# A change to a kernel

A Trainium2 kernel in raw Bass. Each change is traced through the code before it is run; then its result is given, and at the end why.

## The inputs

From the reference program:

~~~python
kernel_name = 'mk_seq_postln_d1_jaxref_r8_c759ae'
_drawn_inputs = setup_inputs
def setup_inputs(seed: int=0):
    np.random.seed(seed)
    _w = jnp.asarray
    def _L0_attn_setup():
        import jax, jax.numpy as jnp
        import numpy as np
        D_MODEL = 128
        N_HEADS = 16
        WINDOW = 32
        SEQ = 512
        BATCH = 1
        NEG_INF = -1e+30
        key = jax.random.key(seed)
        ks = jax.random.split(key, 5)
        scale = 0.02
        inp = {'x': jax.random.normal(ks[0], (BATCH, SEQ, D_MODEL), jnp.float32)}
        for i, name in enumerate(['Wq', 'Wk', 'Wv', 'Wo']):
            inp[name] = jax.random.normal(ks[1 + i], (D_MODEL, D_MODEL), jnp.float32) * scale
        for name in ['bq', 'bk', 'bv', 'bo']:
            inp[name] = jnp.zeros((D_MODEL,), jnp.float32)
        return inp
    _L0_attn_in = _L0_attn_setup()
    def _L0_ffn_setup():
        import jax, jax.numpy as jnp
        import numpy as np
        B, S, D, E, F, TOP_K = (4, 256, 128, 8, 512, 2)
        key = jax.random.key(seed)
        k0, k1, k2, k3 = jax.random.split(key, 4)
        init = lambda k, shape, fan: (jax.random.normal(k, shape, jnp.float32) / np.sqrt(fan)).astype(jnp.float32)
        return {'x': jax.random.normal(k0, (B, S, D), jnp.float32), 'gate_w': init(k1, (D, E), D), 'w1': init(k2, (E, D, F), D), 'b1': jnp.zeros((E, F), jnp.float32), 'w2': init(k3, (E, F, D), F), 'b2': jnp.zeros((E, D), jnp.float32)}
    _L0_ffn_in = _L0_ffn_setup()
    _d = {'L0_attn_x': _L0_attn_in['x'], 'L0_attn_Wq': _L0_attn_in['Wq'], 'L0_attn_bq': _L0_attn_in['bq'], 'L0_attn_Wk': _L0_attn_in['Wk'], 'L0_attn_bk': _L0_attn_in['bk'], 'L0_attn_Wv': _L0_attn_in['Wv'], 'L0_attn_bv': _L0_attn_in['bv'], 'L0_attn_Wo': _L0_attn_in['Wo'], 'L0_attn_bo': _L0_attn_in['bo'], 'L0_ffn_gate_w': _L0_ffn_in['gate_w'], 'L0_ffn_w1': _L0_ffn_in['w1'], 'L0_ffn_b1': _L0_ffn_in['b1'], 'L0_ffn_w2': _L0_ffn_in['w2'], 'L0_ffn_b2': _L0_ffn_in['b2']}
    _x0 = _d['L0_attn_x']
    _d['L0_attn_x'] = jax.random.normal(jax.random.fold_in(jax.random.key(seed), 1), (32, 256, 128), dtype=_x0.dtype)
    del _x0
    return _d
def setup_inputs(seed=0):
    import zlib
    import numpy as np
    out = dict(_drawn_inputs(seed))
    spreads = {'L0_attn_bq': (0.0, 0.8),
     'L0_attn_bk': (0.0, 0.8),
     'L0_attn_bv': (0.0, 0.1),
     'L0_attn_bo': (0.0, 0.1),
     'L0_ffn_b1': (0.0, 0.1),
     'L0_ffn_b2': (0.0, 0.1)}
    factors = {'L0_attn_Wq': 7.801, 'L0_attn_Wk': 7.443}
    for name, (base, spread) in spreads.items():
        noise = np.random.default_rng([zlib.crc32(name.encode()), seed]).standard_normal(out[name].shape)
        drawn = base * np.exp(spread * noise) if base else spread * noise
        out[name] = jnp.asarray(drawn.astype(out[name].dtype))
    for name, factor in factors.items():
        out[name] = (out[name] * factor).astype(out[name].dtype)
    return out
~~~

## The kernel

This version passes the check below. Parts that the changes do not touch are left out, as marked.

~~~python
import numpy as np
import concourse.bass as bass
from concourse import mybir
from contextlib import ExitStack
U32, I32 = mybir.dt.uint32, mybir.dt.int32
FP32, FP16, BF16 = mybir.dt.float32, mybir.dt.float16, mybir.dt.bfloat16
ALU = mybir.AluOpType
ACT = mybir.ActivationFunctionType
AX = mybir.AxisListType
P = 128
B, S, D = 32, 256, 128
H, HD, WINDOW = 16, 8, 32
TILES = B * S // P
TPB = S // P
NJ = P // WINDOW
KEYS = 2 * WINDOW
HALF = H // 2
UP = 64.0
# ... lines 19 to 21 left out
QT = 4
QUADS = TILES // QT
QS = QT * P
GH, GL = 8, 2
MR = 2 * WINDOW
KC = MR + 3 * GL * HD
VW = HD + 1
VC = 2 * 4 * VW
OC = 2 * VW
# ... lines 31 to 37 stand in the diff
ZEROED = 5
NE, F, TOPK = 8, 512, 2
TOKENS = B * S
NT = 256
NH = NT // P
FC = F // P
REGION = TOKENS + NT
SLOTS = TOKENS * TOPK // NT + NE - 1
ROW = 132
YW = D + NE
C_ID, C_E1 = 128, 129
NOWHERE = float((1 << 20) // TOKENS)
WUP = 256.0
# ... lines 51 to 57 stand in the diff
TAB_W = T_SLOT + 2 * SLOTS
def view(ap, dims, offset=0):
    return bass.AP(tensor=ap.tensor, offset=ap.offset + offset, ap=[ap.ap[0]] + dims)
def reach(eng, sem, n):
    if not isinstance(n, int) or n > 0:
        eng.wait_ge(sem, n)
# ... lines 64 to 67 left out
def ready(k):
    t0, size = BATCHES[k]
    return t0 + size + 2
def urgent(k):
# ... lines 72 to 79 stand in the diff
    ctx = ExitStack()
    with ctx:
        def sb(name, shape, dt=FP32):
            return ctx.enter_context(nc.sbuf_tensor(name, shape, dt))
        def sem(name):
            return ctx.enter_context(nc.semaphore(name))
        stage = sb("stage", [P, P])
        tab = sb("tab", [P, TAB_W])
        tri = sb("tri", [P, P], BF16)
        ones16 = sb("ones16", [P, P], BF16)
# ... lines 90 to 103 left out
        Y = sb("Y", [P, TILES, YW])
# ... lines 105 to 108 left out
        VB = sb("VB", [P, 2, 2, QT * NJ, VC])
# ... lines 110 to 114 left out
        def late(words, pattern, dt=FP32, **sizes):
            a = area[:, taken[0]:taken[0] + words]
            taken[0] += words
            return (a if dt == FP32 else a.bitcast(dt)).rearrange(pattern, **sizes)
        E = sb("E", [P, 2, H * KEYS])
# ... lines 120 to 129 left out
        rstd = sb("rstd", [P, TILES])
        vals = sb("vals", [P, TOPK, TILES])
        idx = sb("idx", [P, TOPK, 8])
# ... lines 133 to 142 stand in the diff
        padrow = sb("padrow", [P, NH, ROW])
        wall32 = sb("wall", [P, NE * W_ALL // 2])
        wall = wall32[:, :].bitcast(FP16).rearrange("p (e c) -> p e c", e=NE)
# ... lines 146 to 150 left out
        b2raw = sb("b2raw", [64, NE, D])
        ones2 = sb("ones2", [P, P], FP16)
# ... lines 153 to 161 left out
        past = sb("past", [P, NE, SLOTS])
        expert = sb("expert", [P, SLOTS])
        expert_i = sb("expert_i", [P, SLOTS], I32)
        start_f = sb("start_f", [P, 2, SLOTS])
        start_i = sb("start_i", [P, SLOTS], I32)
        wts = sb("wts", [P, TILES, TOPK])
# ... lines 168 to 182 stand in the diff
        zin = late(ZBUFS * TOPK * CH * D, "p (b k n d) -> p b k n d", b=ZBUFS, k=TOPK, n=CH)
        yout = late(YBUFS * CH * D, "p (b n d) -> p b n d", b=YBUFS, n=CH)
        st2 = late(MBUFS * CH * 6, "p (b n d) -> p b n d", b=MBUFS, n=CH)
        mv2 = late(MBUFS * CH * 2, "p (b n d) -> p b n d", b=MBUFS, n=CH)
        rstd2 = late(MBUFS * CH, "p (b n) -> p b n", b=MBUFS)
        var2 = late(MBUFS * CH, "p (b n) -> p b n", b=MBUFS)
        nmr2 = late(MBUFS * CH, "p (b n) -> p b n", b=MBUFS)
        pS = ctx.enter_context(nc.psum_tensor("pS", [P, 2, 512], FP32))
        pT = ctx.enter_context(nc.psum_tensor("pT", [P, 2, 512], FP32))
        pO = ctx.enter_context(nc.psum_tensor("pO", [P, 2, 512], FP32))
# ... lines 193 to 199 stand in the diff
        consts_in = sem("consts_in")
        masks_in = [sem("masks_in_even"), sem("masks_in_odd")]
        xT_in = [sem(f"xT_in_{n}") for n in range(3)]
# ... lines 203 to 242 left out
        route = sem("route")
        hot16_done = sem("hot16_done")
        carry_done = sem("carry_done")
        rank_full = sem("rank_full")
        rank_read = sem("rank_read")
# ... lines 248 to 258 left out
        count_full = sem("count_full")
# ... lines 260 to 265 left out
        xg_in = [sem(f"xg_in_{n}") for n in range(XBUFS)]
        xgT_full = sem("xgT_full")
        xh_done = sem("xh_done")
# ... lines 269 to 271 left out
        hh_done = sem("hh_done")
        hl_done = sem("hl_done")
        z_full = sem("z_full")
        z_done = sem("z_done")
        dstf_done = sem("dstf_done")
        dst_done = sem("dst_done")
        zs_out = [sem(f"zs_out_{n}") for n in range(ZROWS)]
# ... lines 279 to 296 left out
        def by_twos(eng, step, total):
# ... lines 298 to 301 left out
                for u in range(2):
                    step(i, u)
            for u in range(2):
# ... lines 305 to 311 stand in the diff
        @block.sync
        def _(sp):
            def load_x(g):
                if 0 <= g < QUADS:
                    reach(sp, proj_full, QT * (g - 2))
                    sp.dma_start(xT[:, g % 3, :], xT_in_dram[:, g * QS:(g + 1) * QS]).then_inc(xT_in[g % 3], 16)
                    sp.dma_start(Y[:, g * QT:(g + 1) * QT, 0:D], xt_dram[:, g * QT:(g + 1) * QT, :]).then_inc(y_in[g % 3], 16)
# ... lines 319 to 326 left out
            sp.dma_start(Wox[:, 0:D], wo).then_inc(consts_in, 16)
            sp.dma_start(Wg[:, :], gate_w).then_inc(consts_in, 16)
            sp.dma_start(tab[:, :], c_tab).then_inc(consts_in, 16)
# ... lines 330 to 353 left out
            sp.dma_start(KM_flat[0:MR, 1, :, :], view(c_kmask, [[0, H], [1, WINDOW + QS]])).then_inc(masks_in[1], 16)
            sp.dma_start(Q4[0:MR, 1, :, :], view(c_qhot, [[0, GH], [1, QS]])).then_inc(masks_in[1], 16)
# ... lines 356 to 359 left out
            sp.dma_start(xs[NE * REGION:NE * REGION + NT, :].rearrange("(n p) c -> p n c", p=P), padrow[:, :, :]).then_inc(tail_out, 16)
# ... lines 361 to 369 left out
            for e in range(0, NE, 2):
                row = sp.value_load(pad_i[0:1, e:e + 1], min_val=0, max_val=NE * REGION)
                sp.dma_start(xs[bass.ds(row, NT), :].rearrange("(n p) c -> p n c", p=P), padrow[:, :, :]).then_inc(pads_out, 16)
# ... lines 373 to 375 left out
            def load_rows(s):
                if in_steps(s):
                    row = sp.value_load(start_i[0:1, s:s + 1], min_val=0, max_val=NE * REGION)
                    reach(sp, dstf_done, s - XBUFS + 1)
                    sp.dma_start(xg[:, s % XBUFS, :, :], xs[bass.ds(row, NT), :].rearrange("(n p) c -> p n c", p=P)).then_inc(xg_in[s % XBUFS], 16)
            def load_weights(s):
                if in_steps(s):
                    e = sp.value_load(expert_i[0:1, s:s + 1], min_val=0, max_val=NE - 1)
                    reach(sp, z_full, s - WBUFS + 1)
                    sp.dma_start(wbuf32[:, s % WBUFS, :], wall_words[:, bass.ds(e, 1), :].rearrange("p a c -> p (a c)")).then_inc(wb_in[s % WBUFS], 16)
            load_weights(0)
            load_weights(1)
            for n in range(BODY):
# ... lines 389 to 398 stand in the diff
            zs_t = zs.rearrange("(k p t) d -> p k t d", k=TOPK, p=P)
            def load_chunk(c):
                if in_chunks(c):
# ... lines 402 to 415 left out
        def _(pool):
# ... lines 417 to 423 left out
            pool.memset(VB[:, :, :, :, :], 0.0).then_inc(vb_zero, 1)
            pool.wait_ge(vb_zero, 1)
            for b in range(2):
                pool.memset(view(VB[64 * b:64 * b + 64, 0, b, 0, :], [[2 * QT * NJ * VC, 2], [VW, QT * NJ * 8]], HD), 1.0).then_inc(vb_ones, 1)
# ... lines 428 to 431 left out
            def split_weights(e, n):
# ... lines 433 to 436 left out
                nc.gpsimd.tensor_tensor(up, raw, view(wup[:, :], [[0, F]]), ALU.mult).then_inc(w_up, 1)
# ... lines 438 to 445 left out
            def root_of(k):
                t0, size = BATCHES[k]
# ... lines 448 to 494 left out
        def _(act):
# ... lines 496 to 500 left out
            def split_of(s):
                g, part = s // QT + 1, s % QT
# ... lines 503 to 513 left out
                else:
# ... lines 515 to 518 left out
                    for b in range(2):
                        last = nc.scalar.copy(view(VB[64 * b:64 * b + 64, p, b, n * NJ, :], [[VW, 2 * NJ * 8], [1, HD]]),
# ... lines 521 to 525 left out
            def folded():
                act.wait_ge(setup_mm, 3)
                nc.scalar.copy(Wox[:, D:YW], pO[:, 1, 0:NE]).then_inc(setup_rd, 1)
            def biased():
                act.wait_ge(setup_mm, 4)
                nc.scalar.copy(bias[:, :], pT[:, 0, 0:YW]).then_inc(bias_done, 1)
            def probs(t):
                if live(t):
                    for a in range(2):
                        reach(act, probsT_full, 2 * t + a + 1)
                        reach(act, pv_full, 2 * (t - 1))
                        nc.scalar.copy(PT[:, t % 2, a, :, :].rearrange("p j q -> p (j q)"), pT[:, a, :]).then_inc(probsT_done, 1)
            def exps(t, a):
                if live(t):
                    reach(act, shifted, 2 * t + a + 1)
                    reach(act, probsT_full, 2 * (t - 1))
                    nc.scalar.activation(E[:, t % 2, a * 512:(a + 1) * 512], pS[:, a, :], ACT.Exp, scale=SCORE_SCALE).then_inc(exp_done, 1)
# ... lines 543 to 554 left out
            for e in range(1, NE, 2):
                row = act.value_load(pad_i[0:1, e:e + 1], min_val=0, max_val=NE * REGION)
                act.dma_start(xs[bass.ds(row, NT), :].rearrange("(n p) c -> p n c", p=P), padrow[:, :, :]).then_inc(pads_out, 16)
            act.wait_ge(diff_done, 1)
            nc.scalar.activation(wtmp[:, 1, :], wtmp[:, 0, :], ACT.Exp).then_inc(exp2_done, 1)
            act.wait_ge(exp2_done, 1)
            nc.scalar.activation(wtmp[:, 3, 0:1], wtmp[:, 1, 0:1], ACT.Gelu)
            act.wait_ge(table_done, 1)
# ... lines 563 to 576 stand in the diff
                    reach(act, hl_done, g - 1)
                    for half in range(2):
                        reach(act, h_full, 2 * g + half + 1)
                        for k in range(2):
                            c = 2 * half + k
                            last = nc.scalar.activation(G[:, w, c, :], bank[:, half, k * NT:(k + 1) * NT], ACT.Gelu, scale=1 / (UP * WUP),
                                                        bias=b1_now[:, g % WBUFS, c:c + 1])
                    last.then_inc(gelu_done, 1)
            expert_steps(expert)
            for c in range(CHUNKS + 2):
                if in_chunks(c):
                    u = c % ZBUFS
                    reach(act, z_in[u], 16 * (c // ZBUFS + 1))
                    for n in range(ZA):
                        last = nc.scalar.activation(zin[:, u, 0, n, :], zin[:, u, 0, n, :], ACT.Identity, scale=wts[:, c * CH + n, 0:1])
                    last.then_inc(z0a_done, 1)
                g = c - 2
                if in_chunks(g):
# ... lines 595 to 597 left out
                    for n in range(CH):
                        last = nc.scalar.activation(yout[:, w, n, :], total(g)[:, n * D:(n + 1) * D], ACT.Identity,
                                                    scale=rstd2[:, v, n:n + 1], bias=nmr2[:, v, n:n + 1])
                    last.then_inc(yout_done, 1)
        @block.vector
        def _(dve):
            nc.vector.memset(area[MR:P, :], 0.0).then_inc(km_zero, 1)
            nc.vector.memset(mean_w[:, :], 1.0 / D).then_inc(tables_cast, 1)
            nc.vector.memset(ones_f[:, :], 1.0)
            nc.vector.memset(ones16[:, :], 1.0).then_inc(tables_cast, 1)
            nc.vector.memset(carry[:, :, :], 0.0).then_inc(tables_cast, 1)
            def tables():
                dve.wait_ge(consts_in, 16 * 9)
                nc.vector.tensor_copy(ident16[:, :], ident[:, :]).then_inc(tables_cast, 1)
                nc.vector.tensor_copy(tri[:, :], stage[:, :]).then_inc(tables_cast, 1)
# ... lines 613 to 627 left out
            def chained(ins):
                routes[0] += 1
                ins.then_inc(route, 1)
                dve.wait_ge(route, routes[0])
# ... lines 632 to 636 left out
            def row_max(t, a):
                if live(t):
                    reach(dve, scores_full, 2 * t + a + 1)
                    with nc.allow_low_precision(reason="a shift that numerator and denominator share"):
                        nc.vector.tensor_reduce(out=nmax[:, t % 2, a * HALF:(a + 1) * HALF], in_=pS[:, a, :].rearrange("p (h k) -> p h k", k=KEYS),
                                                axis=AX.X, op=ALU.max, negate=True).then_inc(nmax_done, 1)
            def inverse(t):
                if live(t):
                    reach(dve, pv_full, 2 * (t + 1))
                    nc.vector.reciprocal(rec[:, t % 2, :], view(pO[:, t % 2, :], [[VW, 4 * NJ]], HD)).then_inc(rec_done, 1)
            def normalise(t):
                if live(t):
                    reach(dve, rec_done, t + 1)
                    nc.vector.tensor_tensor(O2[:, t % 2, :, :, :].rearrange("p a j (b d) -> p (a j b) d", d=HD),
                                            view(pO[:, t % 2, :], [[VW, 4 * NJ], [1, HD]]),
                                            view(rec[:, t % 2, :], [[1, 4 * NJ], [0, HD]]), ALU.mult).then_inc(norm_done, 1)
# ... lines 653 to 657 left out
            def split_low(s):
                g, part = s // QT + 1, s % QT
# ... lines 660 to 662 left out
                if part == 0:
                    reach(dve, k_hi, g + 1)
                    nc.vector.scalar_tensor_tensor(out=k_nat[:, p, 1, :], in0=pC[:, :], scalar=kb[:, :], in1=k_nat[:, p, 0, :],
                                                   op0=ALU.add, op1=ALU.subtract).then_inc(k_split, 1)
                elif part == 1:
                    reach(dve, q_hi, g + 1)
                    nc.vector.scalar_tensor_tensor(out=q_nat[:, p, 1, :], in0=pC[:, :], scalar=qb[:, :], in1=q_nat[:, p, 0, :],
                                                   op0=ALU.add, op1=ALU.subtract).then_inc(q_split, 1)
            def spread(t):
                if live(t):
                    reach(dve, r1_done, t + 1)
                    nc.vector.bn_stats(stats[:, t % 2, :], Y[:, t, 0:D]).then_inc(stats_done, 1)
            def moments(t):
                if live(t):
                    reach(dve, stats_done, t + 1)
                    nc.vector.bn_aggr(mv[:, t, :], stats[:, t % 2, :]).then_inc(mv_done, 1)
# ... lines 679 to 685 stand in the diff
                over = lambda column: view(column, [[1, size], [0, NE]])
                chained(nc.vector.tensor_reduce(out=vals[:, 0, t0:t0 + size], in_=logit, axis=AX.X, op=ALU.max))
# ... lines 688 to 721 stand in the diff
                for k in range(len(BATCHES)):
                    if ranked(k) + 1 == s:
                        reach(dve, rank_full, k + 1)
                residual(s - 3)
                for k in range(len(BATCHES)):
# ... lines 727 to 731 left out
                normalise(s - 2)
                row_max(s, 1)
                turn(s - 2)
# ... lines 735 to 747 stand in the diff
                            layer_norm(t, k)
                if s == FIRST:
                    tables()
# ... lines 751 to 761 left out
            dve.wait_ge(count_full, 1)
# ... lines 763 to 773 left out
            then(nc.vector.tensor_scalar(step_rows[:, :], nt[:, :], -float(NT), float(REGION), ALU.mult, ALU.add))
            then(nc.vector.tensor_tensor(past[:, :, :], past[:, :, :], view(step_rows[:, :], [[1, NE], [0, SLOTS]]), ALU.mult))
            then(nc.vector.tensor_reduce(out=start_f[:, 0, :], in_=past[:, :, :].rearrange("p e s -> p s e"), axis=AX.X, op=ALU.add))
            then(nc.vector.tensor_tensor(start_f[:, 1, :], start_f[:, 0, :], tab[:, T_SLOT + SLOTS:T_SLOT + 2 * SLOTS], ALU.add))
            nc.vector.tensor_scalar(start_i[:, :], start_f[:, 1, :], float(NE * REGION), None, ALU.min).then_inc(table_done, 1)
            then(nc.vector.tensor_tensor(wtmp[:, 3, :], vals[:, 1, :], vals[:, 0, :], ALU.subtract))
            nc.vector.tensor_tensor(wtmp[:, 0, :], wtmp[:, 3, :], rstd[:, :], ALU.mult).then_inc(diff_done, 1)
            dve.wait_ge(exp2_done, 1)
            then(nc.vector.tensor_scalar(wtmp[:, 2, :], wtmp[:, 1, :], 1.0, None, ALU.add))
            then(nc.vector.reciprocal(wts[:, :, 0], wtmp[:, 2, :]))
# ... lines 784 to 806 stand in the diff
                    nc.vector.tensor_scalar(dst[:, g % DBUFS, :], dst_f[:, w, :], float(TOKENS), None, ALU.mult).then_inc(dst_done, 1)
            expert_steps(expert_low)
            for c in range(CHUNKS + 2):
                if in_chunks(c):
                    u = c % ZBUFS
                    reach(dve, z_in[u], 16 * (c // ZBUFS + 1))
                    for n in range(ZA, CH):
                        last = nc.vector.tensor_scalar(zin[:, u, 0, n, :], zin[:, u, 0, n, :], wts[:, c * CH + n, 0:1], None, ALU.mult)
                    last.then_inc(z0b_done, 1)
                g = c - 1
                if in_chunks(g):
                    v = g % MBUFS
                    reach(dve, sum_full, g + 1)
                    for n in range(CH):
                        last = nc.vector.bn_stats(st2[:, v, n, :], total(g)[:, n * D:(n + 1) * D])
                    last.then_inc(st2_done, 1)
                    reach(dve, st2_done, g + 1)
                    reach(dve, nmr2_done, g - MBUFS + 1)
                    for n in range(CH):
                        last = nc.vector.bn_aggr(mv2[:, v, n, :], st2[:, v, n, :])
                    last.then_inc(mv2_done, 1)
                    reach(dve, mv2_done, g + 1)
                    reach(dve, rstd2_done, g - MBUFS + 1)
                    nc.vector.tensor_scalar(var2[:, v, :], mv2[:, v, :, 1], EPS, None, ALU.add).then_inc(var2_done, 1)
                g = c - 2
                if in_chunks(g):
# ... lines 833 to 835 left out
                    nc.vector.scalar_tensor_tensor(out=nmr2[:, v, :], in0=mv2[:, v, :, 0], scalar=-1.0, in1=rstd2[:, v, :],
                                                   op0=ALU.mult, op1=ALU.mult).then_inc(nmr2_done, 1)
        @block.tensor
        def _(pe):
            def projections(s):
                g, part = s // QT + 1, s % QT
# ... lines 842 to 852 left out
                else:
# ... lines 854 to 857 left out
                    for m in range(2 * NJ):
                        c = n * P + m * WINDOW
                        for b in range(2):
                            for half in range(1 if c else 2):
                                rows = slice(64 * b, 64 * b + 64) if c else slice(64 * b + 32 * half, 64 * b + 32 * half + 32)
                                keys = x_at[:, c - WINDOW:c + WINDOW] if c else x_at[:, 0:WINDOW]
                                last = nc.tensor.matmul(pC[rows, m * 64:(m + 1) * 64], keys, Wv[:, b * 64:(b + 1) * 64],
# ... lines 865 to 880 left out
            def scores(t, a):
                if live(t):
# ... lines 883 to 888 left out
                    for n in range(GH // 2):
                        gh = GH // 2 * a + n
                        for j in range(NJ):
                            c = (t % QT) * P + j * WINDOW
                            last = nc.tensor.matmul(pS[32 * j:32 * j + 32, a, n * GL * KEYS:(n + 1) * GL * KEYS], Q4[0:KC, g % 2, gh, c:c + WINDOW],
                                                    KM[0:KC, g % 2, :, gh, c:c + KEYS], start=n == 0, stop=True, skip_group_check=True)
                    last.then_inc(scores_full, 1)
            def turn_probs(t, a):
                if live(t):
                    reach(pe, exp_done, 2 * t + a + 1)
                    reach(pe, probsT_done, 2 * (t - 1) + a + 1)
                    for hp in range(4):
                        k = 4 * a + hp
                        last = nc.tensor.transpose(view(pT[:, a, :], [[P, NJ], [1, WINDOW]], hp * WINDOW), E[:, t % 2, k * P:(k + 1) * P], ident[:, :])
                    last.then_inc(probsT_full, 1)
            def shift(t, a):
                if live(t):
                    reach(pe, nmax_done, 2 * t + a + 1)
                    nc.tensor.matmul(pS[:, a, :], ident16[:, :], view(nmax[:, t % 2, a * HALF:(a + 1) * HALF], [[1, HALF], [0, KEYS]]),
                                     start=False, stop=True, skip_group_check=True).then_inc(shifted, 1)
            def weigh(t, a):
                if live(t):
# ... lines 911 to 914 left out
                    for j in range(NJ):
                        for hp in range(4):
                            values = view(VB[:, g % 2, 0, (t % QT) * NJ + j, :], [[NJ * QT * VC, 2], [1, VW]], (4 * a + hp) * VW)
                            last = nc.tensor.matmul(pO[32 * hp:32 * hp + 32, t % 2, (a * NJ + j) * OC:(a * NJ + j + 1) * OC],
                                                    PT[:, t % 2, a, j, hp * WINDOW:(hp + 1) * WINDOW], values, start=True, stop=True, skip_group_check=True)
                    last.then_inc(pv_full, 1)
            def project(t):
                if live(t):
# ... lines 923 to 925 left out
                    nc.tensor.matmul(m_out, attnT[:, t % 2, :], Wox[:, :], start=True, stop=False, skip_group_check=True)
                    nc.tensor.matmul(pM[:, D:YW], xT[:, g % 3, c:c + P], Wgc[:, :], start=False, stop=True, skip_group_check=True).then_inc(proj_full, 1)
            def rank(k):
                t0, size = BATCHES[k]
# ... lines 930 to 940 stand in the diff
                    centre()
                if s == FIRST + 3:
                    make_bias()
# ... lines 944 to 956 left out
                for k in range(len(BATCHES)):
                    if ranked(k) + 1 == s:
                        reach(pe, rank_read, k + 1)
                project(s - 2)
                for k in range(len(BATCHES)):
                    if ranked(k) == s:
                        if live(s - 2):
                            reach(pe, r1_done, s - 2)
# ... lines 965 to 971 stand in the diff
                    reach(pe, xg_in[s % XBUFS], 16 * (s // XBUFS + 1))
                    reach(pe, xl_done, s)
# ... lines 974 to 983 stand in the diff
                    reach(pe, gelu_done, g - 1)
                    for c in range(FC):
                        o = bank[:, c // 2, (c % 2) * NT:(c % 2 + 1) * NT]
                        for m, (part, xp) in enumerate(((0, xh), (0, xl), (1, xh))):
# ... lines 988 to 996 stand in the diff
                    for n in range(NH):
                        o = pO[:, u, n * D:(n + 1) * D]
# ... lines 999 to 1005 stand in the diff
            for c in range(CHUNKS):
                u = c % ZBUFS
                reach(pe, yout_done, c - 3)
                nc.tensor.matmul(total(c), ident[:, :], Y[:, c * CH:(c + 1) * CH, 0:D], start=True, stop=False)
# ... lines 1010 to 1014 left out
def constants():
# ... lines 1016 to 1027 left out
    tab = np.concatenate([(r * TILES + t[None]) / TOKENS, wide(e * REGION), wide(NE - e),
# ... lines 1029 to 1055 left out
~~~

## The check

Each version is built for the chip and then run in the instruction-level simulator with its race detector on. The run must end, and the outputs must be finite and agree with the reference within bounds. A version can fail by a data race, a semaphore race, a deadlock, NaN or inf, wrong values, a read of memory that it has not written, or a refusal by the build. The simulator fills memory that was never written with NaN and refuses most reads of bytes that still belong to an earlier tile. The race detector takes semaphore waits and drains, with what follows from them, as order. Queue order serves between TensorE's matmuls and transposes, except in the row-tile case below; on another engine it does not order a compute instruction's write after an earlier compute instruction's read, whatever the distance. It also counts as data races, when nothing orders them, two engines on one PSUM bank and 32-partition quadrant, reads included; two matmuls from different row tiles of one tiling mode into one bank and quadrant; and two Pool instructions in which different Q7 cores both read or both write the same 16 partitions, the cores being counted from each operand's start partition. A wait on an engine's compute instruction covers its earlier compute instructions. Most reads of SBUF or PSUM bytes last written under another tensor's name are refused, padding included.

## Change 1, to the kernel above

~~~diff
--- before.py
+++ after.py
@@ -31,7 +31,7 @@
 BODY, FILL = 4, 3
 FIRST, LAST = -QT, TILES + 5
 BATCH_SIZES = [8] * 5 + [4] * 4 + [2] * 4
-URGENT = 2
+URGENT, QUICK = 2, 6
 BATCH_START = [sum(BATCH_SIZES[:k]) for k in range(len(BATCH_SIZES))]
 BATCHES = list(zip(BATCH_START, BATCH_SIZES))
 BIG = 1e30
@@ -51,7 +51,8 @@
 BUP = 128.0
 CH = 4
 W_B1, W_B2, W_ALL = 4 * F, 4 * F + 2 * FC, 4 * F + 2 * FC + D
-WBUFS, XBUFS, DBUFS, ZROWS = 4, 3, 4, 3
+WBUFS, XBUFS, DBUFS, ZROWS, HBUFS = 5, 4, 6, 3, 3
+LAG_H, LAG_Z, LAG_O = 2, 4, 5
 CHUNKS = TILES // CH
 ZBUFS, YBUFS, MBUFS, ZA = 4, 3, 3, 2
 T_TOK, T_BASE, T_REV, T_SLOT = 0, TILES, TILES + NE, TILES + 2 * NE
@@ -72,8 +73,12 @@
     return k >= len(BATCHES) - URGENT
 def chosen(k):
     return ready(k) + (0 if urgent(k) else 1)
+def parts(k):
+    if k >= len(BATCHES) - QUICK:
+        return 1
+    return 4 if BATCHES[k][1] > 4 else 2
 def ranked(k):
-    return chosen(k) + (1 if BATCHES[k][1] > 4 else 0)
+    return chosen(k) + parts(k) - (1 if parts(k) == 4 or urgent(k) else 0)
 def build(nc, x, xT_in_dram, wq, wk, wv, wo, bq, bk, bv, bo, gate_w, w1, b1, w2, b2, c_ident, c_kmask, c_qhot, c_tri, c_tab, out):
     xt_dram = x.rearrange("b (t p) d -> p (b t) d", p=P)
     out_t = out.rearrange("b (t p) d -> p (b t) d", p=P)
@@ -133,10 +138,10 @@
         same = sb("same", [P, 8, NE])
         mark = sb("mark", [P, 8, NE])
         rest = sb("rest", [P, 8, NE])
-        hot = sb("hot", [P, TOPK, 8, NE])
+        hot = [sb(n, [P, TOPK, 8, NE]) for n in ("hot_even", "hot_odd")]
         hot16 = sb("hot16", [P, 2, 8 * NE], BF16)
         batch_sum = sb("batch_sum", [P, NE])
-        carry = sb("carry", [P, 2, NE], BF16)
+        carry = sb("carry", [P, 4, NE], BF16)
         where = sb("where", [P, 8, NE])
         picked = sb("picked", [P, TOPK, 8, NE])
         pos = sb("pos", [P, TOPK, TILES], U32)
@@ -168,15 +173,15 @@
         wtmp = sb("wtmp", [P, 4, TILES])
         after_attention = E[:, :, :].rearrange("p b c -> p (b c)")
         xg = after_attention[:, 0:XBUFS * NH * ROW].rearrange("p (b n c) -> p b n c", b=XBUFS, n=NH)
-        xh, xl = (sb(n, [P, 2, NT], FP16) for n in ("xh", "xl"))
-        G = late(2 * FC * NT, "p (b c t) -> p b c t", b=2, c=FC)
-        Hh, Hl = (late(FC * NT, "p (b c t) -> p b c t", FP16, b=2, c=FC) for n in range(2))
+        xh, xl = (sb(n, [P, HBUFS, NT], FP16) for n in ("xh", "xl"))
+        G = VB[:, :, :, :, :].rearrange("p q b n c -> p (q b n c)")[:, 0:2 * FC * NT].rearrange("p (b c t) -> p b c t", b=2, c=FC)
+        Hh, Hl = (late(HBUFS * FC * NT // 2, "p (b c t) -> p b c t", FP16, b=HBUFS, c=FC) for n in range(2))
         before_combine = taken[0]
         wbuf32 = late(WBUFS * W_ALL // 2, "p (b c) -> p b c", b=WBUFS)
         wbuf = wbuf32.rearrange("p b c -> p (b c)").bitcast(FP16).rearrange("p (b c) -> p b c", b=WBUFS)
         b1_now = wbuf32[:, :, W_B1 // 2:W_B2 // 2]
         taken[0] = before_combine
-        dst_f = sb("dst_f", [P, 2, NH])
+        dst_f = sb("dst_f", [P, HBUFS, NH])
         dst = sb("dst", [P, DBUFS, NH], U32)
         zrow = after_attention[:, XBUFS * NH * ROW:XBUFS * NH * ROW + ZROWS * NH * D].rearrange("p (b n d) -> p b n d", b=ZROWS, n=NH)
         taken[0] = 0
@@ -193,7 +198,7 @@
         pC = ctx.enter_context(nc.psum_tensor("pC", [P, 512], FP32))
         pM = ctx.enter_context(nc.psum_tensor("pM", [P, 512], FP32))
         m_out = pM[:, 0:YW]
-        m_rank = pM[:, 256:256 + 8 * NE]
+        m_rank = [pM[:, n:n + 8 * NE] for n in (256, 256 + 8 * NE)]
         xs = nc.dram_tensor("xs", (NE * REGION + NT, ROW), FP32, kind="Internal").ap()
         zs = nc.dram_tensor("zs", (TOPK * TOKENS, D), FP32, kind="Internal").ap()
         proj_in = sem("proj_in")
@@ -305,7 +310,7 @@
                 step(total // 2, u)
             step(total // 2 + 1, 0)
         def expert_steps(step):
-            for s in range(SLOTS + 3):
+            for s in range(SLOTS + LAG_O + 1):
                 step(s)
         def total(c):
             return (pS, pT)[c % 4 // 2][:, c % 2, :]
@@ -389,10 +394,10 @@
                 sp.wait_ge(rows_out[n], 2 * 16 * CHUNKS)
             sp.wait_ge(pads_out, 16 * NE)
             sp.wait_ge(tail_out, 16)
-            load_rows(0)
-            load_rows(1)
+            for s in range(3):
+                load_rows(s)
             for s in range(SLOTS):
-                load_rows(s + 2)
+                load_rows(s + 3)
                 load_weights(s + 2)
             for n in range(ZROWS):
                 sp.wait_ge(zs_out[n], 16 * NH * ((SLOTS + ZROWS - 1 - n) // ZROWS))
@@ -563,14 +568,14 @@
             def expert(s):
                 if in_steps(s):
                     reach(act, xgT_full, s + 1)
-                    nc.scalar.mul(xh[:, s % 2, :], pC[:, 0:NT], UP).then_inc(xh_done, 1)
-                z = s - 3
+                    nc.scalar.mul(xh[:, s % HBUFS, :], pC[:, 0:NT], UP).then_inc(xh_done, 1)
+                z = s - LAG_O
                 if in_steps(z):
                     u, v = z % 2, z % ZROWS
                     reach(act, z_full, z + 1)
                     reach(act, zs_out[v], 16 * NH * (z // ZROWS))
                     nc.scalar.mul(zrow[:, v, :, :].rearrange("p n d -> p (n d)"), pO[:, u, 0:NH * D], 1 / (UP * WUP)).then_inc(z_done, 1)
-                g = s - 1
+                g = s - LAG_H
                 if in_steps(g):
                     w = g % 2
                     bank = (pS, pT)[w]
@@ -679,7 +684,7 @@
             def layer_norm(t, k):
                 reach(dve, rstd_done, k + 1)
                 nc.vector.tensor_scalar(Y[:, t, 0:D], Y[:, t, 0:D], mv[:, t, 0:1], rstd[:, t:t + 1], ALU.subtract, ALU.mult).then_inc(y_done, 1)
-            def first_choice(k):
+            def first_choice_high(k):
                 t0, size = BATCHES[k]
                 logit = Y[:, t0:t0 + size, D:YW]
                 rev = view(tab[:, T_REV:T_REV + NE], [[0, size], [1, NE]])
@@ -688,34 +693,41 @@
                 chained(nc.vector.tensor_tensor(same[:, 0:size, :], logit, over(vals[:, 0, t0:t0 + size]), ALU.is_equal))
                 chained(nc.vector.tensor_tensor(mark[:, 0:size, :], same[:, 0:size, :], rev, ALU.mult))
                 chained(nc.vector.tensor_reduce(out=idx[:, 0, 0:size], in_=mark[:, 0:size, :], axis=AX.X, op=ALU.max))
-                chained(nc.vector.tensor_tensor(hot[:, 0, 0:size, :], rev, over(idx[:, 0, 0:size]), ALU.is_equal))
-                chained(nc.vector.scalar_tensor_tensor(out=rest[:, 0:size, :], in0=hot[:, 0, 0:size, :], scalar=-BIG, in1=logit,
+            def first_choice_low(k):
+                t0, size = BATCHES[k]
+                logit = Y[:, t0:t0 + size, D:YW]
+                rev = view(tab[:, T_REV:T_REV + NE], [[0, size], [1, NE]])
+                over = lambda column: view(column, [[1, size], [0, NE]])
+                chained(nc.vector.tensor_tensor(hot[k % 2][:, 0, 0:size, :], rev, over(idx[:, 0, 0:size]), ALU.is_equal))
+                chained(nc.vector.scalar_tensor_tensor(out=rest[:, 0:size, :], in0=hot[k % 2][:, 0, 0:size, :], scalar=-BIG, in1=logit,
                                                        op0=ALU.mult, op1=ALU.add))
+                chained(nc.vector.tensor_reduce(out=vals[:, 1, t0:t0 + size], in_=rest[:, 0:size, :], axis=AX.X, op=ALU.max))
+                chained(nc.vector.tensor_tensor(same[:, 0:size, :], rest[:, 0:size, :], over(vals[:, 1, t0:t0 + size]), ALU.is_equal))
             def second_choice(k):
                 t0, size = BATCHES[k]
                 rev = view(tab[:, T_REV:T_REV + NE], [[0, size], [1, NE]])
                 over = lambda column: view(column, [[1, size], [0, NE]])
-                chained(nc.vector.tensor_reduce(out=vals[:, 1, t0:t0 + size], in_=rest[:, 0:size, :], axis=AX.X, op=ALU.max))
-                chained(nc.vector.tensor_tensor(same[:, 0:size, :], rest[:, 0:size, :], over(vals[:, 1, t0:t0 + size]), ALU.is_equal))
                 chained(nc.vector.tensor_tensor(mark[:, 0:size, :], same[:, 0:size, :], rev, ALU.mult))
                 chained(nc.vector.tensor_reduce(out=idx[:, 1, 0:size], in_=mark[:, 0:size, :], axis=AX.X, op=ALU.max))
-                chained(nc.vector.tensor_tensor(hot[:, 1, 0:size, :], rev, over(idx[:, 1, 0:size]), ALU.is_equal))
+                chained(nc.vector.tensor_tensor(hot[k % 2][:, 1, 0:size, :], rev, over(idx[:, 1, 0:size]), ALU.is_equal))
                 reach(dve, rank_full, k - 1)
-                nc.vector.tensor_tensor(hot16[:, k % 2, 0:size * NE].rearrange("p (t e) -> p t e", e=NE), hot[:, 0, 0:size, :], hot[:, 1, 0:size, :],
+                nc.vector.tensor_tensor(hot16[:, k % 2, 0:size * NE].rearrange("p (t e) -> p t e", e=NE), hot[k % 2][:, 0, 0:size, :], hot[k % 2][:, 1, 0:size, :],
                                         ALU.add).then_inc(hot16_done, 1)
+            def tally(k):
+                t0, size = BATCHES[k]
                 nc.vector.tensor_scalar(Y[:, t0:t0 + size, C_E1], idx[:, 0, 0:size], -1.0, float(NE), ALU.mult, ALU.add)
                 nc.vector.tensor_copy(Y[:, t0:t0 + size, C_ID], tab[:, T_TOK + t0:T_TOK + t0 + size])
                 dve.wait_ge(hot16_done, k + 1)
                 chained(nc.vector.tensor_reduce(out=batch_sum[:, :], in_=hot16[:, k % 2, 0:size * NE].rearrange("p (t e) -> p e t", e=NE),
                                                 axis=AX.X, op=ALU.add))
-                nc.vector.tensor_tensor(carry[:, (k + 1) % 2, :], carry[:, k % 2, :], batch_sum[:, :], ALU.add).then_inc(carry_done, 1)
+                nc.vector.tensor_tensor(carry[:, (k + 1) % 4, :], carry[:, k % 4, :], batch_sum[:, :], ALU.add).then_inc(carry_done, 1)
             def positions(k):
                 t0, size = BATCHES[k]
                 reach(dve, rank_full, k + 1)
-                nc.vector.tensor_tensor(where[:, 0:size, :], m_rank[:, 0:size * NE].rearrange("p (t e) -> p t e", e=NE),
+                nc.vector.tensor_tensor(where[:, 0:size, :], m_rank[k % 2][:, 0:size * NE].rearrange("p (t e) -> p t e", e=NE),
                                         view(tab[:, T_BASE:T_BASE + NE], [[0, size], [1, NE]]), ALU.add).then_inc(rank_read, 1)
                 dve.wait_ge(rank_read, k + 1)
-                chained(nc.vector.tensor_tensor(picked[:, :, 0:size, :], hot[:, :, 0:size, :], view(where[:, 0, :], [[0, TOPK], [NE, size], [1, NE]]), ALU.mult))
+                chained(nc.vector.tensor_tensor(picked[:, :, 0:size, :], hot[k % 2][:, :, 0:size, :], view(where[:, 0, :], [[0, TOPK], [NE, size], [1, NE]]), ALU.mult))
                 with nc.allow_low_precision(reason="whole numbers below 2 ** 24"):
                     nc.vector.tensor_reduce(out=pos[:, :, t0:t0 + size], in_=picked[:, :, 0:size, :], axis=AX.X, op=ALU.add).then_inc(pos_done, 1)
             for s in range(FIRST, LAST):
@@ -735,13 +747,15 @@
                 moments(s - 3)
                 split_low(s)
                 for k, (t0, size) in enumerate(BATCHES):
-                    per = 2 if size > 4 else size
                     if chosen(k) == s:
-                        first_choice(k)
-                        if size <= 4:
-                            second_choice(k)
-                    if size > 4 and chosen(k) + 1 == s:
+                        first_choice_high(k)
+                    if chosen(k) + parts(k) // 4 == s:
+                        first_choice_low(k)
+                    if chosen(k) + parts(k) // 2 == s:
                         second_choice(k)
+                    if chosen(k) + parts(k) - 1 == s:
+                        tally(k)
+                    per = size if parts(k) == 1 else 1
                     n = (s - chosen(k)) * per
                     if 0 <= n < size:
                         for t in range(t0 + n, t0 + min(size, n + per)):
@@ -784,23 +798,23 @@
             then(nc.vector.tensor_tensor(wts[:, :, 1], wtmp[:, 1, :], wts[:, :, 0], ALU.mult))
             def expert_low(s):
                 if in_steps(s):
-                    u = s % 2
+                    u = s % HBUFS
                     reach(dve, xgT_full, s + 1)
-                    reach(dve, dst_done, s - 1)
+                    reach(dve, dst_done, s - HBUFS + 1)
                     nc.vector.scalar_tensor_tensor(out=dst_f[:, u, :], in0=xg[:, s % XBUFS, :, C_E1], scalar=expert[:, s:s + 1],
                                                    in1=xg[:, s % XBUFS, :, C_ID], op0=ALU.not_equal, op1=ALU.add).then_inc(dstf_done, 1)
                     reach(dve, xh_done, s + 1)
                     nc.vector.scalar_tensor_tensor(out=xl[:, u, :], in0=pC[:, 0:NT], scalar=UP, in1=xh[:, u, :],
                                                    op0=ALU.mult, op1=ALU.subtract).then_inc(xl_done, 1)
-                g = s - 1
+                g = s - LAG_H
                 if in_steps(g):
-                    w = g % 2
-                    flat = lambda h: h[:, w, :, :].rearrange("p c t -> p (c t)")
+                    w, v = g % HBUFS, g % 2
+                    flat = lambda h, n: h[:, n, :, :].rearrange("p c t -> p (c t)")
                     reach(dve, gelu_done, g + 1)
-                    reach(dve, z_full, g - 1)
-                    nc.vector.tensor_scalar(flat(Hh), flat(G), UP, None, ALU.mult).then_inc(hh_done, 1)
+                    reach(dve, z_full, g - HBUFS + 1)
+                    nc.vector.tensor_scalar(flat(Hh, w), flat(G, v), UP, None, ALU.mult).then_inc(hh_done, 1)
                     reach(dve, hh_done, g + 1)
-                    nc.vector.scalar_tensor_tensor(out=flat(Hl), in0=flat(G), scalar=UP, in1=flat(Hh),
+                    nc.vector.scalar_tensor_tensor(out=flat(Hl, w), in0=flat(G, v), scalar=UP, in1=flat(Hh, w),
                                                    op0=ALU.mult, op1=ALU.subtract).then_inc(hl_done, 1)
                     reach(dve, zs_out[(g - DBUFS) % ZROWS], 16 * NH * ((g - DBUFS) // ZROWS + 1) if g >= DBUFS else 0)
                     reach(dve, dstf_done, g + 1)
@@ -930,11 +944,11 @@
                 h16 = hot16[:, k % 2, 0:size * NE]
                 reach(pe, hot16_done, k + 1)
                 reach(pe, carry_done, k)
-                reach(pe, rank_read, k)
-                nc.tensor.matmul(m_rank[:, 0:size * NE], tri[:, :], h16, start=True, stop=False, skip_group_check=True)
+                reach(pe, rank_read, k - 1)
+                nc.tensor.matmul(m_rank[k % 2][:, 0:size * NE], tri[:, :], h16, start=True, stop=False, skip_group_check=True)
                 for n in range(1, size):
-                    nc.tensor.matmul(m_rank[:, n * NE:size * NE], ones16[:, :], h16[:, 0:(size - n) * NE], start=False, stop=False, skip_group_check=True)
-                nc.tensor.matmul(m_rank[:, 0:size * NE], ones16[:, :], view(carry[:, k % 2, :], [[0, size], [1, NE]]),
+                    nc.tensor.matmul(m_rank[k % 2][:, n * NE:size * NE], ones16[:, :], h16[:, 0:(size - n) * NE], start=False, stop=False, skip_group_check=True)
+                nc.tensor.matmul(m_rank[k % 2][:, 0:size * NE], ones16[:, :], view(carry[:, k % 4, :], [[0, size], [1, NE]]),
                                  start=False, stop=True, skip_group_check=True).then_inc(rank_full, 1)
             for s in range(FIRST, LAST):
                 if s == FIRST + 2:
@@ -965,7 +979,7 @@
                         rank(k)
             pe.wait_ge(carry_done, len(BATCHES))
             pe.wait_ge(v_done, 2 * QUADS)
-            nc.tensor.matmul(pC[:, 0:NE], ones16[:, :], carry[:, len(BATCHES) % 2, :], start=True, stop=True).then_inc(count_full, 1)
+            nc.tensor.matmul(pC[:, 0:NE], ones16[:, :], carry[:, len(BATCHES) % 4, :], start=True, stop=True).then_inc(count_full, 1)
             pe.wait_ge(table_done, 1)
             def expert(s):
                 if in_steps(s):
@@ -974,10 +988,10 @@
                     for n in range(NH):
                         last = nc.tensor.transpose(pC[:, n * P:(n + 1) * P], xg[:, s % XBUFS, n, 0:D], ident[:, :])
                     last.then_inc(xgT_full, 1)
-                g = s - 1
+                g = s - LAG_H
                 if in_steps(g):
-                    w = g % 2
-                    bank = (pS, pT)[w]
+                    w = g % HBUFS
+                    bank = (pS, pT)[g % 2]
                     wts1 = wbuf[:, g % WBUFS, 0:2 * F].rearrange("p (m f) -> p m f", m=2)
                     reach(pe, wb_in[g % WBUFS], 16 * (g // WBUFS + 1))
                     reach(pe, xl_done, g + 1)
@@ -988,9 +1002,9 @@
                             last = nc.tensor.matmul(o, wts1[:, part, c * P:(c + 1) * P], xp[:, w, :], start=m == 0, stop=m == 2)
                         if c % 2:
                             last.then_inc(h_full, 1)
-                z = s - 2
+                z = s - LAG_Z
                 if in_steps(z):
-                    u = z % 2
+                    u, v = z % 2, z % HBUFS
                     wts2 = wbuf[:, z % WBUFS, 2 * F:4 * F].rearrange("p (m c d) -> p m c d", m=2, c=FC)
                     reach(pe, hl_done, z + 1)
                     reach(pe, z_done, z - 1)
@@ -999,7 +1013,7 @@
                         nc.tensor.matmul(o, ones2[:, :], wbuf[:, z % WBUFS, W_B2:W_ALL], start=True, stop=False)
                         for c in range(FC):
                             for hp, part in ((Hh, 0), (Hh, 1), (Hl, 0)):
-                                last = nc.tensor.matmul(o, hp[:, u, c, n * P:(n + 1) * P], wts2[:, part, c, :],
+                                last = nc.tensor.matmul(o, hp[:, v, c, n * P:(n + 1) * P], wts2[:, part, c, :],
                                                         start=False, stop=(c == FC - 1 and part == 0 and hp is Hl))
                     last.then_inc(z_full, 1)
             expert_steps(expert)
~~~

### Trace

1. Hunks in order.
 - QUICK=6 is added.
 - WBUFS 4→5, XBUFS 3→4, DBUFS 4→6; HBUFS=3; lags 2, 4, 5.
 - `parts(k)` is new and `ranked` is rewritten.
 - `hot` becomes two tensors; `carry` gets 4 slots.
 - xh, xl, Hh, Hl and dst_f get 3 slots. G moves from `area` onto VB.
 - `m_rank` becomes two column ranges of bank pM.
 - `expert_steps` runs SLOTS+6 trips; row loads run 3 ahead.
 - ACT, DVE and PE expert steps take the new lags.
 - Routing is split into high, low, second and tally. Layer norm's `per` changes.
 - `rank` waits for `rank_read` k-1 and reads carry[k%4].

2. Space. VC = 2·4·9 = 72, so VB has 2·2·16·72 = 4608 words and G needs 2·4·256 = 2048. In E, xg takes 4·2·132 = 1056 words and zrow 768, 1824 of 2048. In `area`, Hh and Hl take 1536 words each, and wbuf takes 5·1092 = 5460, 8532 in all against 8464 before. The size of `area` is not printed; growth is 68 words.

3. Can G overwrite VB while PE still reads it? ACT writes G after `reach(act, h_full, ...)`. Those matmuls follow every `weigh` in PE's program order, and the Trainium skill (TensorE page) has matmuls start and complete in order. The name stays VB. Closed.

4. Expert slots. `xh[:, s % HBUFS, :]` reuses s-3. PE reads that at its step s-1, before the transposes of step s, and ACT waits `xgT_full, s + 1`. DVE's read of xh(s-3) is ordered by PE's `reach(pe, xl_done, s)`. dst_f reuse asks dst_done ≥ s-2, meaning dst(s-3), made in DVE step s-1. Hh/Hl reuse asks z_full ≥ g-2, which is z(g-3). xg reuse asks dstf_done ≥ s-3, and weights ask z_full ≥ s-4; both name the exact old occupant.

5. Does the longer pipeline lock? At PE step s, h(s-2) needs gelu(s-4) from ACT step s-2; z(s-4) needs hl(s-4) from DVE step s-2 and z_done of s-6 from ACT step s-1. ACT step s needs z(s-5), from PE step s-1, then h(s-2). DVE step s needs gelu(s-2) and z(s-5). SP trip s needs z(s-3), from PE step s+1, whose rows and weights are already issued. The last trip is SLOTS+5, which covers z = SLOTS-1. No cycle.

6. Batches: sizes 8×5, 4×4, 2×4. `parts` is 4 for k=0..4, 2 for k=5,6, 1 from k=7.
 - k0: ready 10, chosen 11, ranked 14.
 - k4: t0=32, chosen 43, ranked 46.
 - k5: t0=40, chosen 47, ranked 49. k6: chosen 51, ranked 53.
 - k10: chosen 63, ranked 64. k11 (urgent): chosen 64, ranked 64. k12: 66, 66.

7. Two ranks share step 64 in bank pM. Could DVE read m_rank for k=10 while PE writes for k=11? At s=65 DVE's opening loop takes every k with `ranked(k) + 1 == s`, so it waits for rank_full 11 and then 12 before any read. PE at s=65 waits for rank_read 11 and 12 before `project`. rank(11) needs rank_read 10, from positions(9). If the positions call in the left-out lines stays at ranked+1, that is step 63. Residual(61) is ordered by `reach(pe, r1_done, s - 2)`. No collision in the printed order.

8. carry: tally(k+3) writes slot k%4, which rank(k) reads; second_choice(k+3) has waited for rank_full k+2, past rank(k). hot[k%2]: positions(10) and (11) fall at s=65, and low(12) at 66. C_ID = 128 overwrites logit column 0 in `tally`; `rest` has read the logits earlier in `first_choice_low`, with `chained` waits between.

9. Layer norm schedule. The old `per` was 2 for size 8, so k4 normalised at s=43..46, before k5 at 47. Now `per = size if parts(k) == 1 else 1`. With n = s-43, k4 runs at s=43..50. k5 has per 1 and runs at s=47..50. The two batches now interleave: at s=47 tiles 36 and 40; at 48 tiles 37 and 41; at 49 tiles 38 and 42; at 50 tiles 39 and 43. Batches 0..3 are 8 steps apart and do not overlap.

10. What does that do to `y_done`? `layer_norm` increments it once per tile, so the count stands for "tiles 0..n-1 done" only while tiles run in order. Before s=47 it is 36. Then tile 36→37, 40→38, 37→39, 41→40. So y_done reaches 40 after s=48 with tiles 38 and 39 not yet normalised. A threshold of t0+size = 40 for batch 4 passes too early; a per-tile threshold of t+1 fails too (38 is met by tile 40 before tile 37).

11. Who consumes it? The scatter of Y rows into xs is on Pool in left-out lines, which the diff does not alter. Could `pos_done` order those tiles instead? With the same reservation, positions(4) runs at ranked+1 = 47, before tile 38's normalisation at 49, so it does not cover it. In the old schedule too, positions of a size-8 batch (chosen+2) preceded its last layer norm (chosen+3), so the scatter needed more than `pos_done`; a count of y_done was correct then by tile order. The exact threshold is unseen.

12. Consequence: the DMA reading Y[:, 38..39, 0:D] would be issued with no order against `nc.vector.tensor_scalar(Y[:, t, 0:D], ...)` of those tiles. Only DVE increments y_done, so the wait itself is not raced; the memory is.

13. Remaining: the bn and combine buffers overlay `area` from word 0, now over Hh, Hl and wbuf; SP's zs_out waits cover all z, hence all reads of them. DVE's zs_out wait for g-6 matches slot g%6.

14. Weighing: expert pipeline, rank banks and carry hold by their waits. The one place that does not hold is the interleaved y_done count of batches 4 and 5, where a count-based wait is met by the wrong tiles. The forecast is a data race on Y between the row scatter and layer norm, the reservation being the unprinted threshold.

Verdict before the run: it fails with a data race (chance of passing: 24 in 100).

### Result

The version passed the check. It also gave the right result on a Trainium2 chip.

## Why change 1 passed

A near version failed with a data race:

~~~text
RaceCondition: Single-core race (core 0)
WRITE(carry) without proper synchronization with prior op READ(carry) which is PE instruction #5515, but this WRITE is only synchronized with PE instructions through #5470.
Prior Instruction I-16358 :  PE Matmult out=[dt.float32@pM_set+256:[[512, 128], [1, 16]]] in=[dt.bfloat16@carry_set:[[16, 128], [0, 2], [1, 8]], dt.bfloat16@ones16_set:[[128, 128], [1, 128]]] start_tensor_calc=False stop_tensor_calc=True tile_size=(128, 128) tile_position=(0, 0)  update:S[rank_full]++1
[cut]
~~~

From that version to this one (the hunks that bear on the fault; 3 others are left out):

~~~diff
--- before.py
+++ after.py
@@ -139,8 +139,8 @@
         mark = sb("mark", [P, 8, NE])
         rest = sb("rest", [P, 8, NE])
-        hot = sb("hot", [P, TOPK, 8, NE])
+        hot = [sb(n, [P, TOPK, 8, NE]) for n in ("hot_even", "hot_odd")]
         hot16 = sb("hot16", [P, 2, 8 * NE], BF16)
         batch_sum = sb("batch_sum", [P, NE])
-        carry = sb("carry", [P, 2, NE], BF16)
+        carry = sb("carry", [P, 4, NE], BF16)
         where = sb("where", [P, 8, NE])
         picked = sb("picked", [P, TOPK, 8, NE])
@@ -721,12 +721,12 @@
                 chained(nc.vector.tensor_reduce(out=batch_sum[:, :], in_=hot16[:, k % 2, 0:size * NE].rearrange("p (t e) -> p e t", e=NE),
                                                 axis=AX.X, op=ALU.add))
-                nc.vector.tensor_tensor(carry[:, (k + 1) % 2, :], carry[:, k % 2, :], batch_sum[:, :], ALU.add).then_inc(carry_done, 1)
+                nc.vector.tensor_tensor(carry[:, (k + 1) % 4, :], carry[:, k % 4, :], batch_sum[:, :], ALU.add).then_inc(carry_done, 1)
             def positions(k):
                 t0, size = BATCHES[k]
                 reach(dve, rank_full, k + 1)
-                nc.vector.tensor_tensor(where[:, 0:size, :], m_rank[:, 0:size * NE].rearrange("p (t e) -> p t e", e=NE),
+                nc.vector.tensor_tensor(where[:, 0:size, :], m_rank[k % 2][:, 0:size * NE].rearrange("p (t e) -> p t e", e=NE),
                                         view(tab[:, T_BASE:T_BASE + NE], [[0, size], [1, NE]]), ALU.add).then_inc(rank_read, 1)
                 dve.wait_ge(rank_read, k + 1)
-                chained(nc.vector.tensor_tensor(picked[:, :, 0:size, :], hot[:, :, 0:size, :], view(where[:, 0, :], [[0, TOPK], [NE, size], [1, NE]]), ALU.mult))
+                chained(nc.vector.tensor_tensor(picked[:, :, 0:size, :], hot[k % 2][:, :, 0:size, :], view(where[:, 0, :], [[0, TOPK], [NE, size], [1, NE]]), ALU.mult))
                 with nc.allow_low_precision(reason="whole numbers below 2 ** 24"):
                     nc.vector.tensor_reduce(out=pos[:, :, t0:t0 + size], in_=picked[:, :, 0:size, :], axis=AX.X, op=ALU.add).then_inc(pos_done, 1)
@@ -945,9 +945,9 @@
                 reach(pe, hot16_done, k + 1)
                 reach(pe, carry_done, k)
-                reach(pe, rank_read, k)
-                nc.tensor.matmul(m_rank[:, 0:size * NE], tri[:, :], h16, start=True, stop=False, skip_group_check=True)
+                reach(pe, rank_read, k - 1)
+                nc.tensor.matmul(m_rank[k % 2][:, 0:size * NE], tri[:, :], h16, start=True, stop=False, skip_group_check=True)
                 for n in range(1, size):
-                    nc.tensor.matmul(m_rank[:, n * NE:size * NE], ones16[:, :], h16[:, 0:(size - n) * NE], start=False, stop=False, skip_group_check=True)
-                nc.tensor.matmul(m_rank[:, 0:size * NE], ones16[:, :], view(carry[:, k % 2, :], [[0, size], [1, NE]]),
+                    nc.tensor.matmul(m_rank[k % 2][:, n * NE:size * NE], ones16[:, :], h16[:, 0:(size - n) * NE], start=False, stop=False, skip_group_check=True)
+                nc.tensor.matmul(m_rank[k % 2][:, 0:size * NE], ones16[:, :], view(carry[:, k % 4, :], [[0, size], [1, NE]]),
                                  start=False, stop=True, skip_group_check=True).then_inc(rank_full, 1)
             for s in range(FIRST, LAST):
@@ -980,5 +980,5 @@
             pe.wait_ge(carry_done, len(BATCHES))
             pe.wait_ge(v_done, 2 * QUADS)
-            nc.tensor.matmul(pC[:, 0:NE], ones16[:, :], carry[:, len(BATCHES) % 2, :], start=True, stop=True).then_inc(count_full, 1)
+            nc.tensor.matmul(pC[:, 0:NE], ones16[:, :], carry[:, len(BATCHES) % 4, :], start=True, stop=True).then_inc(count_full, 1)
             pe.wait_ge(table_done, 1)
             def expert(s):
~~~

The tightest place is `carry`. The new `ranked` gives batch 10 (t0=58, size 2, chosen 63) step 64 instead of 63. Batch 11 is chosen at 64, and its `tally` runs in that step. DVE's opening wait for batch 10, `if ranked(k) + 1 == s`, therefore moves from step 64 to 65, after that tally.

In the near version `tally(k+1)` writes `carry[:, (k + 1) % 2, :]` evaluated at k+1, which is slot k%2, the one `rank(k)` reads. `reach(dve, rank_full, k - 1)` in `second_choice(k+1)` covers only ranks up to k-1. The message names this kind of pair: a carry WRITE against a carry READ in a matmul with a 16-column output, so a size-2 batch. The read has no offset into `carry`, so it is slot 0 and k is even; of the size-2 batches 10 and 12 only batch 10 has a later tally, so the pair is rank(10) against tally(11).

With four slots the slot of `rank(k)` is next written by `tally(k+3)`, after a wait for `rank_full` k+2, which covers rank k+1 and so rank k. The rule is the checker's, as the message applies it: a write after another engine's read needs a wait that covers the read. Before the change, the opening wait at step 64 for `rank_full` 11 protected the two slots. Splitting `hot` and `m_rank` guards the same overlap of batches; neither was run alone.

The trace in hindsight. Steps 11 and 12 went wrong, and step 14 built the verdict on them. The interleaving in step 9 and the count in step 10 are right: `per = size if parts(k) == 1 else 1` makes batches 4 and 5 alternate at steps 47 to 50, so `y_done` reaches 40 with tiles 38 and 39 open. Step 10 then tried the thresholds t0+size and t+1, and step 12 spoke of a DMA issued without order.

No printed line waits on `y_done`, so the printed code supported the odd count order and not a race; the run reported none. Step 11 also placed `positions(4)` at 47 by supposition, since its call is not printed.

Step 8 had the deciding fact, four `carry` slots against the `rank_full` wait, and closed it correctly in one clause. It did not set it beside the moved `ranked`: step 6 lists batches 10 and 11 both ranked at 64, which shows why two slots would have failed and what the widening was for.

To carry over. When a schedule change lets two batches overlap, recount, for each buffer that rotates by batch, which earlier read the writer's wait covers against the number of slots. Do not forecast a race from a semaphore count whose waiter is not printed.
